# A change to a kernel

A Trainium2 kernel in raw Bass. Each change is traced through the code before it is run; then its result is given, and at the end why.

## The inputs

From the reference program:

~~~python
kernel_name = 'mk_adaln_ffn_d2_seqx_r4_cb9d26'
~~~

The reference program's inputs, by name, type and shape:

~~~text
x: float32 [4, 512, 256]
cond_8: float32 [4, 8]
L0_cond_weight: float32 [8, 256, 256]
L0_cond_mask: float32 [256, 256]
L0_cond_bias: float32 [256]
L0_ffn_router_w: float32 [8, 256]
L0_ffn_expert_weights: float32 [8, 256, 256]
L1_cond_W_base: float32 [256, 256]
L1_cond_b_base: float32 [256]
L1_cond_As: float32 [8, 16, 256]
L1_cond_Bs: float32 [8, 256, 16]
L1_ffn_gate_w: float32 [256, 8]
L1_ffn_exp_gate: float32 [8, 256, 352]
L1_ffn_exp_up: float32 [8, 256, 352]
L1_ffn_exp_down: float32 [8, 352, 256]
L1_ffn_sh_gate: float32 [2, 256, 352]
L1_ffn_sh_up: float32 [2, 256, 352]
L1_ffn_sh_down: float32 [2, 352, 256]
~~~

## The kernel

This version passes the check below. Parts that the changes do not touch are left out, as marked.

~~~python
from contextlib import ExitStack
import concourse.bass as bass
from concourse import mybir
ALU = mybir.AluOpType
ACT = mybir.ActivationFunctionType
AX = mybir.AxisListType
F32 = mybir.dt.float32
F16 = mybir.dt.float16
I32 = mybir.dt.int32
P = 128
HI, LO = 0, 1
PASSES = ((HI, HI), (LO, HI), (HI, LO))
SWB = 64.0
SH0 = SWB
SX = 8.0
SW = 64.0
SWC = 32.0
SH1 = SX * SWC
SA = 512.0
LORA_SCALE = 2.0
EPS_TOPK = 1e-6
FAR = 1e30
def build_program(nc, cond_gt, cond_er, xT, x, wc, mask, bias0, router, w0, wbase, bias1, lora_a, lora_b,
                  gate, w1, out):
    _, KT, N = xT.shape
    D = KT * P
    B = cond_er.shape[1]
    GH, _, TQ = wc.shape[1:4]
    Q = P // TQ
    E = gate.shape[2]
    S = N // B
    NT = N // P
    TPB = S // P
    PAIRS = E // 2
    PW = 2 * D
    NEXP, WE = w1.shape[1:]
    FT = 3
    F = (WE - FT * D) // (2 * KT)
    FS = [min(P, F - P * f) for f in range(FT)]
    SHARED = NEXP - E
    FLAT = NEXP * WE
    NP = NT
    PIECE = FLAT // NP
    SHARES = 8
    K_TOP = 2
    HALF = P // 2
    TILES = ((N * K_TOP + E * (HALF - 1)) // HALF + 1) // 2
    FULL = (N * K_TOP // HALF - E) // 2
    OWNERS = FULL + 2 * (TILES - FULL)
    PAD = E
    MIXED = TILES - FULL
    CYCLE = TILES // (MIXED + 1)
    TURNS = MIXED - 1
    TWO = NT // 2
    SF = SHARED * F
    REST = SF % P
    ST = SF // P + 1
    SR = [P] * (ST - 1) + [REST]
    DOWN_PASSES = [((HI, HI), (LO, HI), (HI, LO))] * (ST - 1) + [((HI, HI), (HI, LO))]
    EARLY = 3 * ST
    DOWN = {ST + 1: 0, EARLY - 1: 1, EARLY + 1: 2}
    WARM = 8
    SCALED = {EARLY + 1: (0, 1), EARLY + 3: (2,), B * ST - 1: (3,)}
    ROW = 2 * D
    DUMMY = 2 * P
    ENTRIES = K_TOP * NT
    w1_flat = w1.rearrange("p e w -> p (e w)")
    token_store = nc.dram_tensor("token_store", (N, ROW), F16).ap()
    results = nc.dram_tensor("results", (DUMMY + K_TOP * N, D), F32).ap()
    with ExitStack() as ctx:
        def sb(name, shape, dt, where=ctx):
            return where.enter_context(nc.sbuf_tensor(name, shape, dt))
        def sem(name):
            return ctx.enter_context(nc.semaphore(name))
        def flat(ap):
            return ap.rearrange("p a b -> p (a b)")
# ... lines 77 to 82 left out
        wls = sb("wls", [P, B, 2, KT, D], F16)
# ... lines 84 to 93 left out
        before = sb("before", [P, P], F16)
        ones16 = sb("ones16", [P, P], F16)
        lane16 = sb("lane16", [P, P], F16)
        tile16 = sb("tile16", [P, TILES], F16)
        order16 = sb("order16", [P, ENTRIES], F16)
        lane = sb("lane", [P, 1], F32)
        dummy = sb("spare", [P, TILES], F32)
        slot_hi = sb("slot_hi", [P, ENTRIES], F32)
        slot_lo = sb("slot_lo", [P, ENTRIES], F32)
        inv = sb("inv", [P, 2, TILES], F32)
        row_f = sb("row_f", [P, TILES], F32)
# ... lines 105 to 156 left out
        acts = sb("acts", [P, 2, ST, 2, S], F16)
        hot_lo = yg0[:].rearrange("p k t d -> p (k t d)").bitcast(F16).rearrange("p (n m) -> p n m", n=ENTRIES)
        hot_hi = wls[:].rearrange("p b a k d -> p (b a k d)")[:, 0:ENTRIES * 2 * TILES].rearrange(
            "p (n a i) -> p n a i", n=ENTRIES, a=2)
        wc_in = x1[:].rearrange("p a b -> p (a b)").rearrange("p (h k q w) -> p h k q w", h=GH, k=KT, q=TQ)
        w0_in = [w1s[:, hl, FLAT - (n + 1) * 2 * KT * PW:FLAT - n * 2 * KT * PW].bitcast(F32)
                 .rearrange("p (k w) -> p k w", k=KT) for hl in range(2) for n in range(2)]
        x_in = [w1s[:, hl, FLAT - 4 * KT * PW - (n + 1) * 2 * KT * S:FLAT - 4 * KT * PW - n * 2 * KT * S].bitcast(F32)
                .rearrange("p (k w) -> p k w", k=KT) for hl in range(2) for n in range(2)]
        YW = 2 * K_TOP * TPB * D
        yg = [yg0[:]] + [w1s[:, HI, FLAT - (n + 1) * YW:FLAT - n * YW].bitcast(F32)
                         .rearrange("p (k t d) -> p k t d", k=K_TOP, t=TPB) for n in range(B - 1)]
        bank = [ctx.enter_context(nc.psum_tensor(f"bank{i}", [P, 512], F32)) for i in range(8)]
        bank16 = [b[:].bitcast(F16) for b in bank]
        names = (
            "s_y",
            "s_mask",
            "s_small",
            "s_lw",
            "s_tok",
            "s_const",
            "s_pool",
            "s_dve",
            "s_warm",
            "s_mix",
            "s_mixed",
            "s_wacc",
            "s_rsp",
            "s_bsc",
            "s_h",
            "s_hhi",
            "s_hlo",
            "s_w0hi",
            "s_w0lo",
            "s_log",
            "s_lg",
            "s_exq",
            "s_exp",
            "s_r0",
            "s_bias",
            "s_ffn",
            "s_comb",
            "s_pchi",
            "s_pcsc",
            "s_pclo",
            "s_lbw",
            "s_lora",
            "s_wlf",
            "s_wlhi",
            "s_wllo",
            "s_tr",
            "s_trhi",
            "s_trlo",
            "s_rt",
            "s_rows",
            "s_sel",
            "s_rank",
            "s_idx",
            "s_ranked",
            "s_hot",
            "s_inv",
            "s_taken",
            "s_rowid",
            "s_gu",
            "s_sil",
            "s_prod",
            "s_ahi",
            "s_alo",
            "s_dn",
            "s_acc",
            "s_own_gu",
            "s_own_dn",
            "s_ra",
            "s_rx",
            "s_rg",
            "s_ru",
            "s_rsil",
            "s_rprod",
            "s_rhi",
            "s_rlo",
            "s_rc",
            "s_rcx",
            "s_rd",
            "s_ry",
            "s_w1",
            "s_scaled",
            "s_add1",
            "s_cmb",
            "s_out",
        )
        sm = {n: sem(n) for n in names}
        s_wc = [sem(f"s_wc{c}") for c in range(GH * KT)]
        s_x1 = [sem(f"s_x1{c}") for c in range(2)]
        s_xin = [sem(f"s_xin{c}") for c in range(B)]
        s_w0in = [sem(f"s_w0in{c}") for c in range(PAIRS)]
        s_piece = [sem(f"s_piece{c}") for c in range(NP)]
        s_row = [sem(f"s_row{c}") for c in range(2)]
        s_put = [sem(f"s_put{c}") for c in range(2)]
        s_yg = [sem(f"s_yg{c}") for c in range(B)]
        SMALL = 16 * 5
        PARTS = [slice(0, TPB), slice(TPB, NT)]
        ALL = slice(0, NT)
        block = ctx.enter_context(nc.Block())
        def w_gu(hl, k, g, f):
            full = SF - REST
            o = k * 2 * SF + (g * full + f * P if f < ST - 1 else 2 * full)
            return w1s[:, hl, o:o + (P if f < ST - 1 else 2 * REST)]
        def w_dn(hl, f):
            o = KT * 2 * SF + f * D
            return w1s[:, hl, o:o + D]
        def chunk(c, hl):
            return xs[:, c * TPB:(c + 1) * TPB, hl].rearrange("p t k n -> p k t n")
        def side(i):
            return i % 2
        def h_bank(i):
            return bank[(i + 4) % 6 if i < B * KT else 4 + i % 2]
        def turned():
            return bank[6][:, 0:2 * D].rearrange("p (t k n) -> p t k n", t=2, k=KT)
        def known(i):
            return not isinstance(i, int) or 0 <= i < TILES
        def again(i):
            return not isinstance(i, int) or i >= 2
        def mixed(i):
            return i % CYCLE == 0 and 0 < i < TILES
        def slot_tile(i):
            return FULL + i // CYCLE - 1 if mixed(i) else i - i // CYCLE
        def owner(i):
            return FULL + 2 * (i // CYCLE - 1) if mixed(i) else slot_tile(i)
        def landed(i, par):
            return i * 8 + (16 - 8 * par)
        def run_tiles(eng, step, ahead):
            for s in range(-2, 3):
                step(s, s % 2)
            pairs = (TILES - 3 - ahead) // 2
            with eng.Fori(0, pairs) as j:
                step(j * 2 + 3, 1)
                step(j * 2 + 4, 0)
            for s in range(3 + 2 * pairs, TILES + 1):
                step(s, s % 2)
        @block.sync
        def _(sp):
# ... lines 298 to 302 left out
            def load_x(c):
                sp.dma_start(x_in[c], xT[:, :, c * S:(c + 1) * S]).then_inc(s_xin[c], 16)
            def load_w0(j):
                sp.dma_start(w0_in[j], w0[:, :, j * PW:(j + 1) * PW]).then_inc(s_w0in[j], 16)
# ... lines 307 to 321 left out
            def keep(c):
                sp.wait_ge(sm["s_rows"], (c + 1) * TPB)
                sp.dma_start(token_store[c * S:(c + 1) * S, :].rearrange("(t p) w -> p t w", p=P),
                             xrow[:, c * TPB:(c + 1) * TPB]).then_inc(sm["s_tok"], 16)
# ... lines 326 to 360 left out
        def _(pool):
            done = [0]
            def link(ins):
                done[0] += 1
                ins.then_inc(sm["s_pool"], 1)
                pool.wait_ge(sm["s_pool"], done[0])
# ... lines 367 to 369 left out
            nc.gpsimd.iota(lane16[:], [[1, P]], base=0, channel_multiplier=0, allow_small_or_imprecise_dtypes=True)
            nc.gpsimd.iota(tile16[:], [[1, TILES]], base=0, channel_multiplier=0,
                           allow_small_or_imprecise_dtypes=True)
            nc.gpsimd.iota(order16[:], [[1, ENTRIES]], base=2, channel_multiplier=0,
                           allow_small_or_imprecise_dtypes=True)
            nc.gpsimd.iota(lane[:], [[0, 1]], base=0, channel_multiplier=1, allow_small_or_imprecise_dtypes=True)
            nc.gpsimd.iota(dummy[:], [[0, TILES // 2], [P, 2]], base=0, channel_multiplier=1,
                           allow_small_or_imprecise_dtypes=True)
# ... lines 378 to 384 left out
            link(nc.gpsimd.memset(ones16[:], 1.0))
            nc.gpsimd.affine_select(out=ident16[:], in_=ones16[:], compare_op=ALU.is_equal, fill=0.0, base=0,
                                    pattern=[[-1, P]], channel_multiplier=1)
            nc.gpsimd.affine_select(out=before[:], in_=ones16[:], compare_op=ALU.is_gt, fill=0.0, base=0,
                                    pattern=[[1, P]], channel_multiplier=-1).then_inc(sm["s_const"], 1)
            for i in range(NP):
                pool.wait_ge(sm["s_pcsc"], i + 1)
                for n in range(SHARES):
                    part = slice(n * PIECE // SHARES, (n + 1) * PIECE // SHARES)
                    at = slice(i * PIECE + part.start, i * PIECE + part.stop)
                    ins = nc.gpsimd.tensor_tensor(w1s[:, LO, at], piece[:, i % 2, part], w1s[:, HI, at], ALU.subtract)
                ins.then_inc(sm["s_pclo"], 1)
            pool.wait_ge(sm["s_tok"], 16 * B)
            pool.wait_ge(sm["s_rowid"], 1)
            def fetch(i):
                if i >= 2:
                    pool.wait_ge(sm["s_ra"], i - 1)
                pool.indirect_dma_start(rows[:, i % 2], None, token_store,
                                        bass.IndirectOffsetOnAxis(row_in[:, slot_tile(i):slot_tile(i) + 1], 0)
                                        ).then_inc(s_row[i % 2], 16)
            def put(i):
                pool.wait_ge(sm["s_ry"], i + 1)
                pool.indirect_dma_start(results,
                                        bass.IndirectOffsetOnAxis(row_out[:, slot_tile(i):slot_tile(i) + 1], 0),
                                        yb[:, i % 2], None).then_inc(s_put[i % 2], 16)
# ... lines 410 to 421 left out
        def _(act):
            def h_hi(layer, c):
                act.wait_ge(sm["s_bsc"], 1)
                for o in range(KT):
                    i = layer * B * KT + c * KT + o
                    act.wait_ge(sm["s_h"], i + 1)
                    nc.scalar.activation(hs[:, HI, o, c * S:(c + 1) * S], h_bank(i)[:], ACT.Identity,
                                         bias=b_sc[:, layer, o:o + 1]).then_inc(sm["s_hhi"], 1)
            def w0_hi(j):
                act.wait_ge(s_w0in[j], 16)
                nc.scalar.activation(w0s[:, HI, :, j * PW:(j + 1) * PW], w0_in[j], ACT.Copy,
                                     scale=SW).then_inc(sm["s_w0hi"], 1)
# ... lines 434 to 443 left out
            def exps(n, tiles, scale):
                act.wait_ge(sm["s_exq"], n + 1)
                nc.scalar.activation(ex[:, tiles], ex[:, tiles], ACT.Exp, scale=scale).then_inc(sm["s_exp"], 1)
# ... lines 447 to 456 left out
            def add_bias(t):
                nc.scalar.activation(x1[:, t], x1[:, t], ACT.Identity, bias=BIAS[:, t:t + 1]).then_inc(sm["s_bias"], 1)
            def tr_hi(m):
                act.wait_ge(sm["s_tr"], m + 1)
                nc.scalar.activation(xs[:, 2 * m:2 * m + 2, HI], turned(), ACT.Copy, scale=SX).then_inc(sm["s_trhi"], 1)
            def copy_rows(c, tiles=(0, TPB - 1)):
                for t in range(c * TPB + tiles[0], c * TPB + tiles[1] + 1):
                    act.wait_ge(sm["s_rt"], t + 1)
                    nc.scalar.activation(xrow[:, t], bank16[4 + t % 2][:, 0:2 * D],
                                         ACT.Copy).then_inc(sm["s_rows"], 1)
            def split_piece(i):
                act.wait_ge(s_piece[i], 16)
                nc.scalar.activation(w1s[:, HI, i * PIECE:(i + 1) * PIECE], piece[:, i % 2], ACT.Copy,
                                     scale=SW).then_inc(sm["s_pchi"], 1)
                act.wait_ge(sm["s_pchi"], i + 1)
                nc.scalar.activation(piece[:, i % 2], piece[:, i % 2], ACT.Copy, scale=SW).then_inc(sm["s_pcsc"], 1)
            def wl_hi(b):
                act.wait_ge(sm["s_wlf"], b + 1)
                nc.scalar.activation(flat(wls[:, b, HI]), wl[:, b % 2], ACT.Copy).then_inc(sm["s_wlhi"], 1)
# ... lines 476 to 499 left out
            def shared_act(i):
                c, f, p = i // ST, i % ST, side(i)
                M = SR[f]
# ... lines 503 to 519 left out
            for i in range(EARLY):
                shared_act(i)
                if i == ST + 1:
                    exps(2, ALL, 1.0 / (SH1 * SW))
            def step(s, par):
                i, q = s + 1, 1 - par
                if known(i):
# ... lines 527 to 541 left out
            act.wait_ge(sm["s_prod"], EARLY)
            run_tiles(act, step, 1)
            act.wait_ge(sm["s_rprod"], TILES)
            for i in range(EARLY, B * ST):
# ... lines 546 to 553 left out
        def _(dve):
            done = [0]
            def link(ins):
                done[0] += 1
                ins.then_inc(sm["s_dve"], 1)
                dve.wait_ge(sm["s_dve"], done[0])
            def h_lo(layer, c):
                for o in range(KT):
                    i = layer * B * KT + c * KT + o
                    dve.wait_ge(sm["s_hhi"], i + 1)
                    nc.vector.scalar_tensor_tensor(hs[:, LO, o, c * S:(c + 1) * S], h_bank(i)[:],
                                                   b_sc[:, layer, o:o + 1], hs[:, HI, o, c * S:(c + 1) * S],
                                                   ALU.add, ALU.subtract).then_inc(sm["s_hlo"], 1)
            def masked(b):
                dve.wait_ge(sm["s_mixed"], b + 1)
                nc.vector.scalar_tensor_tensor(wacc[:, b], bank[b][:], SWB, mask_in[:], ALU.mult,
                                               ALU.mult).then_inc(sm["s_wacc"], 1)
            def w0_lo(j):
                dve.wait_ge(sm["s_w0hi"], j + 1)
                cols = slice(j * PW, (j + 1) * PW)
                nc.vector.scalar_tensor_tensor(w0s[:, LO, :, cols], w0_in[j], SW, w0s[:, HI, :, cols],
                                               ALU.mult, ALU.subtract).then_inc(sm["s_w0lo"], 1)
# ... lines 576 to 578 left out
            dve.wait_ge(sm["s_y"], 16)
            nc.vector.tensor_tensor(mix[:], stack[:].unsqueeze(1).to_broadcast([P, GH * B, Q]),
                                    ycol[:].unsqueeze(2).to_broadcast([P, GH * B, Q]),
                                    ALU.mult).then_inc(sm["s_mix"], 1)
            dve.wait_ge(sm["s_mask"], 16)
# ... lines 584 to 596 left out
            def each(a, tiles):
                return a[:, tiles].unsqueeze(2).to_broadcast([P, tiles.stop - tiles.start, E])
            def per_expert(a):
                return a.unsqueeze(1).to_broadcast([P, NT, E])
            def top(src, best, onehot, tiles):
                h = tiles.stop - tiles.start
                link(nc.vector.tensor_reduce(best[:, tiles], src, AX.X, ALU.max))
                link(nc.vector.tensor_tensor(t1[:, tiles], src, each(best, tiles), ALU.is_equal))
                link(nc.vector.tensor_tensor(t1[:, tiles], t1[:, tiles],
                                             rank_e[:].unsqueeze(1).to_broadcast([P, h, E]), ALU.mult))
                link(nc.vector.tensor_reduce(K1[:, tiles], t1[:, tiles], AX.X, ALU.max))
                link(nc.vector.tensor_tensor(onehot[:, tiles], t1[:, tiles], each(K1, tiles), ALU.is_equal))
            def largest(tiles):
                top(lg[:, tiles], M1, oh1, tiles)
                nc.vector.tensor_tensor(ex[:, tiles], lg[:, tiles], each(M1, tiles),
                                        ALU.subtract).then_inc(sm["s_exq"], 1)
            def second(tiles):
                link(nc.vector.scalar_tensor_tensor(t2[:, tiles], oh1[:, tiles], -FAR, lg[:, tiles], ALU.mult, ALU.add))
                top(t2[:, tiles], M2, oh2, tiles)
                link(nc.vector.tensor_tensor(t1[:, tiles], oh1[:, tiles], oh2[:, tiles], ALU.add))
            def shares0(part, tiles):
                dve.wait_ge(sm["s_exp"], part + 1)
                link(nc.vector.tensor_tensor(t1[:, tiles], ex[:, tiles], t1[:, tiles], ALU.mult))
                link(nc.vector.tensor_reduce(S2[:, tiles], t1[:, tiles], AX.X, ALU.add))
# ... lines 621 to 629 left out
                nc.vector.scalar_tensor_tensor(BIAS[:, tiles], S2[:, tiles], SH0 * SW, SUM[:, tiles], ALU.mult,
                                               ALU.mult).then_inc(sm["s_r0"], 1)
            def take_logits(layer, part, tiles):
                dve.wait_ge(sm["s_log"], 5 if layer else 2 * part + 1)
                at = bank[6 + layer][:, tiles.start * E:tiles.stop * E].rearrange("p (t e) -> p t e", e=E)
                ins = nc.vector.tensor_copy(lg[:, tiles], at)
                ins.then_inc(sm["s_lg"], 1)
                dve.wait_ge(sm["s_lg"], 2 * layer + part + 1)
            dve.wait_ge(sm["s_const"], 1)
            take_logits(0, 0, PARTS[0])
# ... lines 640 to 646 left out
            def tr_lo(m):
                dve.wait_ge(sm["s_trhi"], m + 1)
                nc.vector.scalar_tensor_tensor(xs[:, 2 * m:2 * m + 2, LO], turned(), SX, xs[:, 2 * m:2 * m + 2, HI],
                                               ALU.mult, ALU.subtract).then_inc(sm["s_trlo"], 1)
            def lora_scaled(b):
                if b >= 2:
                    dve.wait_ge(sm["s_lora"], b - 1)
                nc.vector.tensor_scalar(lbw[:, b % 2], lb[:], ercol[:, b:b + 1], LORA_SCALE * SWC, ALU.mult,
                                        ALU.mult).then_inc(sm["s_lbw"], 1)
            def wl_sum(b):
                dve.wait_ge(sm["s_lora"], b + 1)
                nc.vector.scalar_tensor_tensor(wl[:, b % 2], wb_in[:], SWC, bank[7][:], ALU.mult,
                                               ALU.add).then_inc(sm["s_wlf"], 1)
                if b + 1 < B:
                    lora_scaled(b + 1)
            def wl_lo(b):
                dve.wait_ge(sm["s_wlhi"], b + 1)
                nc.vector.tensor_tensor(flat(wls[:, b, LO]), wl[:, b % 2], flat(wls[:, b, HI]),
                                        ALU.subtract).then_inc(sm["s_wllo"], 1)
# ... lines 666 to 703 left out
                    second(PARTS[1])
            def shares1():
                dve.wait_ge(sm["s_exp"], 3)
                link(nc.vector.tensor_tensor(t1[:], oh1[:], oh2[:], ALU.add))
                link(nc.vector.tensor_tensor(t1[:], ex[:], t1[:], ALU.mult))
                link(nc.vector.tensor_reduce(S2, t1[:], AX.X, ALU.add))
                link(nc.vector.reciprocal(REC, S2))
                link(nc.vector.tensor_scalar(REC, REC, 1.0 / (SA * SW), None, ALU.mult))
                link(nc.vector.tensor_tensor(coef[:], t1[:], each(REC, ALL), ALU.mult))
                link(nc.vector.tensor_tensor(t1[:], oh1[:], coef[:], ALU.mult))
                link(nc.vector.tensor_reduce(W1, t1[:], AX.X, ALU.add))
                link(nc.vector.tensor_tensor(t1[:], oh2[:], coef[:], ALU.mult))
                nc.vector.tensor_reduce(W2, t1[:], AX.X, ALU.add).then_inc(sm["s_w1"], 1)
                dve.wait_ge(sm["s_w1"], 1)
            def groups():
                dve.wait_ge(sm["s_rank"], 1)
                link(nc.vector.tensor_scalar(cnt[:], bank[6][:, NT * E:NT * E + E], float(HALF - 1), None, ALU.add))
                nc.vector.tensor_scalar(whole[:], cnt[:], 7, None, ALU.arith_shift_right)
                link(nc.vector.tensor_scalar(cnt[:], cnt[:], 6, None, ALU.arith_shift_right))
                nc.vector.tensor_scalar(scan[:, 0, PAD:PAD + E], whole[:], 2.0, None, ALU.mult)
                link(nc.vector.scalar_tensor_tensor(scan[:, 0, PAD + E:], whole[:], -2.0, cnt[:], ALU.mult, ALU.add))
                for a, b, d in ((0, 1, 1), (1, 2, 2), (2, 1, 4), (1, 2, 8)):
                    link(nc.vector.tensor_tensor(scan[:, b, PAD:], scan[:, a, PAD:], scan[:, a, PAD - d:PAD - d + 2 * E],
                                                 ALU.add))
            def jumps(step):
                rank = bank[6][:, 0:NT * E].rearrange("p (t e) -> p t e", t=NT)
                if step == 0:
                    nc.vector.tensor_scalar(room[:], whole[:], float(P), None, ALU.mult)
                    link(nc.vector.tensor_tensor(base[:].rearrange("p a e -> p (a e)"), scan[:, 2, PAD:],
                                                 scan[:, 0, PAD:], ALU.subtract))
                    link(nc.vector.tensor_tensor(jump[:], base[:, 1], base[:, 0], ALU.subtract))
                    link(nc.vector.scalar_tensor_tensor(jump[:], jump[:], float(HALF), room[:], ALU.mult,
                                                        ALU.subtract))
                if step == 1:
                    nc.vector.scalar_tensor_tensor(t2[:], per_expert(base[:, 0]), float(HALF), rank, ALU.mult, ALU.add)
                    link(nc.vector.tensor_tensor(t1[:], rank, per_expert(room[:]), ALU.is_ge))
                    link(nc.vector.tensor_tensor(t1[:], t1[:], per_expert(jump[:]), ALU.mult))
                    nc.vector.tensor_tensor(t2[:], t2[:], t1[:], ALU.add).then_inc(sm["s_ranked"], 1)
                    dve.wait_ge(sm["s_ranked"], 1)
            def slots(step):
                if step == 0:
                    link(nc.vector.tensor_tensor(t1[:], oh1[:], t2[:], ALU.mult))
                    link(nc.vector.tensor_reduce(W1, t1[:], AX.X, ALU.add))
                if step == 1:
                    link(nc.vector.tensor_tensor(t1[:], oh2[:], t2[:], ALU.mult))
                    link(nc.vector.tensor_reduce(W2, t1[:], AX.X, ALU.add))
                    link(nc.vector.tensor_copy(idx[:], st[:, 7:9]))
                    link(nc.vector.tensor_scalar(idx[:], idx[:], 7, None, ALU.arith_shift_right))
                    link(nc.vector.tensor_copy(slot_hi[:], idx[:].rearrange("p k t -> p (k t)")))
                    link(nc.vector.scalar_tensor_tensor(slot_lo[:], slot_hi[:], -float(P),
                                                        st[:, 7:9].rearrange("p k t -> p (k t)"), ALU.mult, ALU.add))
            def hot_lanes(k):
                dve.wait_ge(sm["s_pclo"], NP)
                for n in range(k * ENTRIES // 8, (k + 1) * ENTRIES // 8):
                    nc.vector.tensor_scalar(hot_lo[:, n], lane16[:], slot_lo[:, n:n + 1], None, ALU.is_equal)
            def hot_tiles(step):
                shape = [P, ENTRIES, TILES]
                if step == 0:
                    link(nc.vector.tensor_tensor(hot_hi[:, :, 1], tile16[:].unsqueeze(1).to_broadcast(shape),
                                                 slot_hi[:].unsqueeze(2).to_broadcast(shape), ALU.is_equal))
                if step == 1:
                    nc.vector.tensor_scalar(hot_hi[:, :, 0], hot_hi[:, :, 1], lane[:, 0:1], None, ALU.mult)
                if step == 2:
                    nc.vector.tensor_tensor(hot_hi[:, :, 1], hot_hi[:, :, 1],
                                            order16[:].unsqueeze(2).to_broadcast(shape),
                                            ALU.mult).then_inc(sm["s_hot"], 1)
            def slot_tokens():
                dve.wait_ge(sm["s_inv"], 1)
                nc.vector.tensor_copy(inv[:].rearrange("p a i -> p (a i)"), bank[7][:, 0:2 * TILES]
                                      ).then_inc(sm["s_taken"], 1)
                dve.wait_ge(sm["s_taken"], 1)
                link(nc.vector.scalar_tensor_tensor(row_f[:], inv[:, 1], float(P), inv[:, 0], ALU.mult, ALU.add))
                link(nc.vector.scalar_tensor_tensor(aux_f[:], inv[:, 1], 0.0, dummy[:], ALU.is_equal, ALU.mult))
                link(nc.vector.tensor_tensor(row_out[:], row_f[:], aux_f[:], ALU.add))
                link(nc.vector.tensor_scalar(aux_f[:], inv[:, 1], NT + 1.5, -float(N), ALU.is_gt, ALU.mult))
                link(nc.vector.scalar_tensor_tensor(row_f[:], row_f[:], -float(DUMMY), aux_f[:], ALU.add, ALU.add))
                nc.vector.tensor_scalar(row_in[:], row_f[:], 0.0, None, ALU.max).then_inc(sm["s_rowid"], 1)
            def tile_experts(step):
                if step == 0:
                    link(nc.vector.tensor_tensor(tile_no[:], tile_no[:],
                                                 scan[0:1, 2, PAD:].unsqueeze(1).to_broadcast([1, OWNERS, 2 * E]),
                                                 ALU.is_ge))
                    return
                if step == 1:
                    link(nc.vector.tensor_reduce(tef[:], tile_no[:], AX.X, ALU.add))
                    return
                link(nc.vector.tensor_scalar(odd[:], tef[:], E - 0.5, -float(E * WE), ALU.is_gt, ALU.mult))
                link(nc.vector.tensor_scalar(tef[:], tef[:], float(2 * E - 1), float(WE), ALU.min, ALU.mult))
                link(nc.vector.tensor_tensor(tef[:], tef[:], odd[:], ALU.add))
                link(nc.vector.tensor_scalar(te[:], tef[:], float(SHARED * WE), None, ALU.add))
                by, full = CYCLE - 1, te[:, owner(2):owner(2) + (CYCLE - 1) * (TURNS + 1)]
                full = full.rearrange("p (j n) -> p j n", n=by)
                half = te[:, FULL:FULL + 2 * MIXED].rearrange("p (j n) -> p j n", n=2)
                nc.vector.tensor_copy(te7[:, :, 0:by], full[:, 0:TURNS])
                nc.vector.tensor_copy(te7[:, :, by:CYCLE + 1], full[:, 1:TURNS + 1, 0:2])
                nc.vector.tensor_copy(te7[:, :, CYCLE + 1], half[:, 0:TURNS, 0])
                nc.vector.tensor_copy(te7[:, :, CYCLE + 2], half[:, 1:MIXED, 0]).then_inc(sm["s_idx"], 1)
            def combine(t):
                c, q = t // TPB, t % TPB
                dve.wait_ge(sm["s_add1"], t + 1)
                nc.vector.scalar_tensor_tensor(x1[:, t], yg[c][:, 1, q], W2[:, t:t + 1], x1[:, t],
                                               ALU.mult, ALU.add).then_inc(sm["s_cmb"], 1)
            def shared_dve(i, between=None):
                c, f, p = i // ST, i % ST, side(i)
                M = SR[f]
                up = bank[2 * p + 1][0:M] if f < ST - 1 else bank[2 * p][0:M]
                dve.wait_ge(sm["s_sil"], i + 1)
                if i >= 2:
                    dve.wait_ge(sm["s_alo"], i - 1)
                    dve.wait_ge(sm["s_ahi"], i - 1)
                nc.vector.scalar_tensor_tensor(prod[0:M, p], up, SA / (SH1 * SW), sil[0:M, p], ALU.mult,
                                               ALU.mult).then_inc(sm["s_prod"], 1)
                if i == 1:
                    h_lo(1, B - 1)
                if between is not None:
                    between()
                dve.wait_ge(sm["s_ahi"], i + 1)
                low = acts[:, c % 2, f, LO] if f < ST - 1 else acts[REST:2 * REST, c % 2, f, HI]
                nc.vector.tensor_tensor(low, prod[0:M, p], acts[0:M, c % 2, f, HI],
                                        ALU.subtract).then_inc(sm["s_alo"], 1)
            def accumulate(c, tiles=()):
                if c == B - 1:
                    dve.wait_ge(sm["s_cmb"], NT)
                for q in range(TPB):
                    t = c * TPB + q
                    if c == 0:
                        hot_lanes(q + 1)
                    dve.wait_ge(sm["s_dn"], t + 1)
                    nc.vector.scalar_tensor_tensor(x1[:, t], bank[4 + q][:, 0:D], 1.0 / (SA * SW), x1[:, t],
                                                   ALU.mult, ALU.add).then_inc(sm["s_acc"], 1)
                    if tiles:
                        combine(tiles[q])
            tr_lo(TWO - 1)
            between = {5: lambda: jumps(0), 6: lambda: slots(0), 7: lambda: hot_lanes(0), 8: lambda: hot_lanes(5),
                       9: lambda: hot_lanes(6), 10: lambda: hot_lanes(7), 11: lambda: hot_tiles(1),
                       14: lambda: tile_experts(0), 15: lambda: tile_experts(1), 16: lambda: tile_experts(2)}
            for i in range(EARLY):
                shared_dve(i, between.get(i))
                if i == 2:
                    take_logits(1, 0, ALL)
                    largest(ALL)
                    second(ALL)
                    nc.vector.tensor_copy(sel16[:, NT:], t1[:]).then_inc(sm["s_sel"], 1)
                if i == 4:
                    groups()
                if i == 5:
                    jumps(1)
                if i == 6:
                    slots(1)
                if i == 9:
                    hot_tiles(0)
                if i == 11:
                    hot_tiles(2)
                if i == 12:
                    slot_tokens()
                if i in DOWN:
                    accumulate(DOWN[i])
            def step(s, par):
                i, q = s - 1, 1 - par
                if known(i):
                    dve.wait_ge(sm["s_rc"], i + 1)
                    if again(i):
                        dve.wait_ge(sm["s_rd"], i - 1)
                    n = FT - 1
                    nc.vector.tensor_copy(aT[:, q, 0:n].rearrange("p f a n -> p (f a n)").bitcast(F32),
                                          bank[5][:, 0:n * P])
                    nc.vector.tensor_copy(aT[0:FS[n], q, n].rearrange("p a n -> p (a n)").bitcast(F32),
                                          bank[5][0:FS[n], n * P:FT * P]).then_inc(sm["s_rcx"], 1)
                i = s + 2
                if known(i):
                    dve.wait_ge(sm["s_ra"], i + 1)
                    if again(i):
                        dve.wait_ge(sm["s_ru"], i - 1)
                    nc.vector.tensor_copy(rT[:, par].rearrange("p a k n -> p (a k n)").bitcast(F32),
                                          bank[4][:, 0:D]).then_inc(sm["s_rx"], 1)
                i = s + 1
                if known(i):
                    dve.wait_ge(sm["s_ru"], i + 1)
                    dve.wait_ge(sm["s_rsil"], i + 1)
                    nc.vector.scalar_tensor_tensor(prod[:, q, 0:F], bank[2 * q + 1][:, 0:F], SA / (SH1 * SW),
                                                   sil[:, q, 0:F], ALU.mult, ALU.mult).then_inc(sm["s_rprod"], 1)
                    dve.wait_ge(sm["s_rhi"], i + 1)
                    nc.vector.tensor_tensor(ract[:, q, LO], prod[:, q, 0:F], ract[:, q, HI],
                                            ALU.subtract).then_inc(sm["s_rlo"], 1)
            dve.wait_ge(sm["s_ahi"], EARLY)
            run_tiles(dve, step, 2)
            shares1()
            t = 0
            for i in range(EARLY, B * ST):
                shared_dve(i)
                if i in DOWN:
                    accumulate(DOWN[i], range(TPB))
                    t = TPB
                elif TPB <= t < 2 * TPB:
                    combine(t)
                    combine(t + 1)
                    t += 2
            for t in range(t, NT):
                combine(t)
            accumulate(B - 1)
        @block.tensor
        def _(pe):
            def group(out_ap, terms, s=None):
                for i, (l, r) in enumerate(terms):
                    mm = nc.tensor.matmul(out_ap, l, r, start=(i == 0), stop=(i == len(terms) - 1))
                if s is not None:
                    mm.then_inc(sm[s], 1)
                return mm
            def pair(outs, upper, lower, s):
                for i in range(len(upper)):
                    for out_ap, terms in zip(outs, (upper, lower)):
                        l, r = terms[i]
                        mm = nc.tensor.matmul(out_ap, l, r, start=(i == 0), stop=(i == len(terms) - 1))
                mm.then_inc(sm[s], 1)
# ... lines 918 to 930 left out
            def project0(c):
                for o in range(KT):
                    i = c * KT + o
                    if i >= 6:
                        pe.wait_ge(sm["s_hlo"], i - 5)
                    group(h_bank(i)[:], [(wacc[:, c, k * D + o * P:k * D + (o + 1) * P], x_in[c][:, k])
                                         for k in range(KT)], "s_h")
            def project1(c):
                for o in range(KT):
                    i = B * KT + c * KT + o
                    pe.wait_ge(sm["s_hlo"], i - 1)
                    group(h_bank(i)[:].rearrange("p (t n) -> p t n", n=P),
                          [(wls[:, c, a, k, o * P:(o + 1) * P], xs[:, c * TPB:(c + 1) * TPB, b, k])
                           for k in range(KT) for a, b in PASSES], "s_h")
            def logits(layer, c):
                pe.wait_ge(sm["s_hlo"], (layer * B + c + 1) * KT)
                for t in range(c * TPB, (c + 1) * TPB):
                    mm = group(bank[6 + layer][:, t * E:(t + 1) * E],
                               [(hs[:, a, k, t * P:(t + 1) * P], rs[:, layer, b, k, :])
                                for k in range(KT) for a, b in PASSES])
                if c % 2 == 1 or (layer == 0 and c == 0):
                    mm.then_inc(sm["s_log"], 1)
# ... lines 953 to 960 left out
            def lora(b):
                pe.wait_ge(sm["s_lbw"], b + 1)
                if b >= 1:
                    pe.wait_ge(sm["s_wlf"], b)
                for k in range(KT):
                    mm = nc.tensor.matmul(bank[7][:, k * D:(k + 1) * D], la[:, k * P:(k + 1) * P], lbw[:, b % 2],
                                          start=True, stop=True)
                mm.then_inc(sm["s_lora"], 1)
            def transposes(m):
                pe.wait_ge(sm["s_comb"], (m + 1) * 2 * E)
                if m == 0:
                    pe.wait_ge(sm["s_bias"], 2)
                    pe.wait_ge(sm["s_lg"], 2)
                else:
                    pe.wait_ge(sm["s_trlo"], m)
                for a in range(2):
                    for k in range(KT):
                        o = (a * KT + k) * P
                        mm = nc.tensor.transpose(bank[6][:, o:o + P], x1[:, 2 * m + a, k * P:(k + 1) * P], ident[:])
                mm.then_inc(sm["s_tr"], 1)
            def token_rows(c, tiles):
                for t in range(c * TPB + tiles[0], c * TPB + tiles[1] + 1):
                    if t >= c * TPB + 2:
                        pe.wait_ge(sm["s_rows"], t - 1)
                    for a in range(2):
                        for k in range(KT):
                            o = (a * KT + k) * P
                            mm = nc.tensor.transpose(bank16[4 + t % 2][:, o:o + P], hs[:, a, k, t * P:(t + 1) * P],
                                                     ident16[:])
                    mm.then_inc(sm["s_rt"], 1)
            def layer1_input(c):
                pe.wait_ge(sm["s_trlo"], (c + 1) * TPB // 2)
                pe.wait_ge(sm["s_wllo"], c + 1)
                if c >= 1:
                    pe.wait_ge(sm["s_rows"], c * TPB)
                project1(c)
# ... lines 997 to 1018 left out
                            layer1_input(c)
                        if j == 2:
                            pe.wait_ge(sm["s_hlo"], (B + c + 1) * KT)
                            token_rows(c, (0, 1))
                        if j == 3:
                            if m == 3:
                                pe.wait_ge(sm["s_wlf"], B)
                            logits(1, c)
                            token_rows(c, (2, 3))
            def down(c, parts=(range(ST),)):
                for part in parts:
                    pe.wait_ge(sm["s_alo"], c * ST + part[-1] + 1)
                    for q in range(TPB):
                        if part[0] == 0:
                            if c == 0:
                                pe.wait_ge(sm["s_rows"], NT)
                                pe.wait_ge(sm["s_ranked"], 1)
                            else:
                                pe.wait_ge(sm["s_acc"], (c - 1) * TPB + q + 1)
                                if q == TPB - 1:
                                    pe.wait_ge(sm["s_taken"], 1)
                        for f in part:
                            for n, (a, b) in enumerate(DOWN_PASSES[f]):
                                mm = nc.tensor.matmul(bank[4 + q][:, 0:D],
                                                      acts[:, c % 2, f, a, q * P:(q + 1) * P], w_dn(b, f),
                                                      start=(f == 0 and n == 0), stop=(f == ST - 1 and n == 1))
                        if part[-1] == ST - 1:
                            mm.then_inc(sm["s_dn"], 1)
            def gate_up(i, between=None):
                c, f, p = i // ST, i % ST, side(i)
                if i == 0:
                    pe.wait_ge(sm["s_pclo"], -(-SHARED * WE // PIECE))
                if i >= 2:
                    pe.wait_ge(sm["s_prod"], i - 1)
                else:
                    pe.wait_ge(sm["s_comb"], NT * E - 4 + 4 * i)
                for g in range(2 if f < ST - 1 else 1):
                    if g and between is not None:
                        transposes(between)
                    mm = group(bank[2 * p + g][0:P if f < ST - 1 else 2 * REST],
                               [(w_gu(a, k, g, f), hs[:, b, k, c * S:(c + 1) * S])
                                for k in range(KT) for a, b in PASSES])
                mm.then_inc(sm["s_gu"], 1)
            def ranks():
                pe.wait_ge(sm["s_sel"], 1)
                sel = sel16[:].rearrange("p t e -> p (t e)")
                nc.tensor.matmul(bank[6][:, 0:NT * E], before[:], sel[:, NT * E:], start=True, stop=False)
                for d in range(1, NT):
                    nc.tensor.matmul(bank[6][:, 0:NT * E], ones16[:], sel[:, (NT - d) * E:(2 * NT - d) * E],
                                     start=False, stop=(d == NT - 1))
                for t in range(NT, 2 * NT):
                    mm = nc.tensor.matmul(bank[6][:, NT * E:NT * E + E], ones16[:], sel[:, t * E:(t + 1) * E],
                                          start=(t == NT), stop=(t == 2 * NT - 1))
                mm.then_inc(sm["s_rank"], 1)
            def inverse():
                pe.wait_ge(sm["s_hot"], 1)
                pe.wait_ge(sm["s_acc"], TPB)
                for n in range(ENTRIES):
                    mm = nc.tensor.matmul(bank[7][:, 0:2 * TILES], hot_lo[:, n],
                                          hot_hi[:, n].rearrange("p a i -> p (a i)"),
                                          start=(n == 0), stop=(n == ENTRIES - 1))
                mm.then_inc(sm["s_inv"], 1)
            def experts(ap):
                return nc.values_load_multi_w_load_instructions(
                    ap, engines=(nc.tensor.engine,), min_val=SHARED * WE, max_val=(NEXP - 1) * WE,
                    skip_runtime_bounds_check_because="the table's entries are clamped where it is made")[1]
            for i in range(EARLY):
                if i == EARLY - 1:
                    pe.wait_ge(sm["s_idx"], 1)
                    places = experts(te[0:1, 0:4]) + experts(te[0:1, FULL:FULL + 1])
                gate_up(i, TWO - 1 if i == 0 else None)
                if i == 1:
                    layer1_input(B - 1)
                if i == 2:
                    logits(1, B - 1)
                if i == 3:
                    token_rows(B - 1, (0, 1))
                if i == 4:
                    token_rows(B - 1, (2, 3))
                    ranks()
                if i == 12:
                    inverse()
                if i in DOWN:
                    down(DOWN[i])
            def step(s, par, down_at, gate_at, down_own=None, gate_own=None):
                q = 1 - par
                i = s + 2
                if known(i):
                    pe.wait_ge(s_row[par], landed(i, par))
                    if isinstance(i, int) and i == 1:
                        pe.wait_ge(sm["s_rx"], i)
                    for a in range(2):
                        for k in range(KT):
                            o = (a * KT + k) * P
                            mm = nc.tensor.transpose(bank16[4][:, o:o + P], rows[:, par, o:o + P], ident16[:])
                    mm.then_inc(sm["s_ra"], 1)
                i = s - 1
                if known(i):
                    pe.wait_ge(sm["s_rcx"], i + 1)
                    if again(i):
                        pe.wait_ge(sm["s_ry"], i - 1)
                    if down_own is None:
                        group(bank[6 + q][:, 0:D],
                              [(aT[0:FS[f], q, f, a], w1s[0:FS[f], b, bass.ds(down_at + (KT * 2 * F + f * D), D)])
                               for f in range(FT) for a, b in PASSES], "s_rd")
                    else:
                        pe.wait_ge(sm["s_own_dn"], down_own)
                        pair((bank[6 + q][0:HALF, 0:D], bank[6 + q][HALF:P, 0:D]),
                             [(aT[0:FS[f], q, f, a, 0:HALF],
                               w1s[0:FS[f], b, bass.ds(down_at + (KT * 2 * F + f * D), D)])
                              for f in range(FT) for a, b in PASSES],
                             [(aT[0:FS[f], q, f, a, HALF:P], own_dn[0:FS[f], b, f * D:(f + 1) * D])
                              for f in range(FT) for a, b in PASSES], "s_rd")
                i = s
                if known(i):
                    pe.wait_ge(sm["s_rlo"], i + 1)
                    for f in range(FT):
                        for a in range(2):
                            o = (2 * f + a) * P
                            mm = nc.tensor.transpose(bank16[5][0:FS[f], o:o + P],
                                                     ract[:, par, a, f * P:f * P + FS[f]], ident16[:])
                    mm.then_inc(sm["s_rc"], 1)
                i = s + 2
                if known(i):
                    pe.wait_ge(sm["s_rx"], i + 1)
                    if gate_own is not None:
                        pe.wait_ge(sm["s_own_gu"], gate_own)
                    for g, done in enumerate(("s_rg", "s_ru")):
                        if gate_own is None:
                            group(bank[2 * par + g][:, 0:F],
                                  [(rT[:, par, a, k], w1s[:, b, bass.ds(gate_at + (k * 2 + g) * F, F)])
                                   for k in range(KT) for a, b in PASSES], done)
                        else:
                            pair((bank[2 * par + g][0:HALF, 0:F], bank[2 * par + g][HALF:P, 0:F]),
                                 [(rT[:, par, a, k, 0:HALF], w1s[:, b, bass.ds(gate_at + (k * 2 + g) * F, F)])
                                  for k in range(KT) for a, b in PASSES],
# ... lines 1155 to 1157 left out
            for s in range(-2, 3):
                step(s, s % 2, places[owner(s - 1)] if s >= 1 else None, places[-1 if mixed(s + 2) else owner(s + 2)],
                     gate_own=16 if mixed(s + 2) else None)
            with pe.Fori(0, TURNS) as j:
                d0, d1, d3, g1, g2, d2, g3 = experts(te7[0:1, bass.ds(j, 1), :].rearrange("p a b -> p (a b)"))
                step(j * CYCLE + 3, 1, d0, d3)
                step(j * CYCLE + 4, 0, d1, g1)
                step(j * CYCLE + 5, 1, d2, g2, down_own=j * 16 + 16)
                step(j * CYCLE + 6, 0, d3, g3, gate_own=j * 16 + 32)
            last = slice(owner(TILES - CYCLE - 2), FULL)
            places = experts(te[0:1, last])
            low = experts(te[0:1, OWNERS - 2:OWNERS - 1])
            for s in range(3 + CYCLE * TURNS, TILES + 1):
                step(s, s % 2, low[0] if mixed(s - 1) else places[owner(s - 1) - last.start],
                     places[owner(s + 2) - last.start] if known(s + 2) else None,
                     down_own=16 * MIXED if mixed(s - 1) else None)
# ... lines 1174 to 1185 left out
def kernel(x, cond_8, L0_cond_weight, L0_cond_mask, L0_cond_bias, L0_ffn_router_w, L0_ffn_expert_weights,
# ... lines 1187 to 1190 left out
    from concourse.bass_utils import run_bass_kernel_spmd
    Bb, S, D = x.shape
    N, KT = Bb * S, D // P
    E, R, _ = L1_cond_As.shape
    F = L1_ffn_exp_gate.shape[2]
    TQ = 4
    def by_k(a):
        return np.ascontiguousarray(a.reshape(KT, P, -1).transpose(1, 0, 2))
    def swiglu_rows(wg, wu, wd):
        n = wg.shape[0]
        gu = np.concatenate([wg, wu], axis=2).reshape(n, KT, P, 2 * F).transpose(2, 0, 1, 3).reshape(P, n, -1)
        ft = -(-F // P)
        dn = np.zeros((n, ft * P, D), wd.dtype)
        dn[:, :F] = wd
        dn = dn.reshape(n, ft, P, D).transpose(2, 0, 1, 3).reshape(P, n, -1)
        return np.concatenate([gu, dn], axis=2)
    def side_by_side(wg, wu, wd):
        g, u = (w.transpose(1, 0, 2).reshape(D, -1) for w in (wg, wu))
        full = g.shape[1] // P * P
        gu = np.concatenate([g[:, :full], u[:, :full], u[:, full:], g[:, full:]], axis=1)
        dn = np.zeros((full + P, D), wd.dtype)
        dn[:g.shape[1]] = wd.reshape(-1, D)
        dn[g.shape[1]:] = dn[full:g.shape[1]]
        return np.concatenate([w.reshape(-1, P, w.shape[1]).transpose(1, 0, 2).reshape(P, -1)
                               for w in (gu, dn)], axis=1)
    x = np.asarray(x)
# ... lines 1217 to 1220 left out
    ins = {
# ... lines 1222 to 1236 left out
        "gate": by_k(c(L1_ffn_gate_w)),
        "w1": np.ascontiguousarray(np.concatenate([shared, routed], axis=1).reshape(P, -1, routed.shape[1] // E)),
    }
    nc = bacc.Bacc("TRN2", target_bir_lowering=False, num_devices=1)
    aps = {n: nc.dram_tensor(n, a.shape, mybir.dt.from_np(a.dtype), kind="ExternalInput").ap()
           for n, a in ins.items()}
    out = nc.dram_tensor("out", (P, N // P, D), F32, kind="ExternalOutput").ap()
# ... lines 1244 to 1247 left out
~~~

## The check

Each version is built for the chip and then run in the instruction-level simulator with its race detector on. The run must end, and the outputs must be finite and agree with the reference within bounds. A version can fail by a data race, a semaphore race, a deadlock, NaN or inf, wrong values, a read of memory that it has not written, or a refusal by the build. The simulator fills memory that was never written with NaN and refuses most reads of bytes that still belong to an earlier tile. The race detector takes semaphore waits and drains, with what follows from them, as order. Queue order serves between TensorE's matmuls and transposes, except in the row-tile case below; on another engine it does not order a compute instruction's write after an earlier compute instruction's read, whatever the distance. It also counts as data races, when nothing orders them, two engines on one PSUM bank and 32-partition quadrant, reads included; two matmuls from different row tiles of one tiling mode into one bank and quadrant; and two Pool instructions in which different Q7 cores both read or both write the same 16 partitions, the cores being counted from each operand's start partition. A wait on an engine's compute instruction covers its earlier compute instructions. Most reads of SBUF or PSUM bytes last written under another tensor's name are refused, padding included.

## Change 1, to the kernel above

~~~diff
--- before.py
+++ after.py
@@ -213,6 +213,7 @@
             "s_rank",
             "s_idx",
             "s_ranked",
+            "s_even",
             "s_hot",
             "s_inv",
             "s_taken",
@@ -756,16 +757,21 @@
                 dve.wait_ge(sm["s_pclo"], NP)
                 for n in range(k * ENTRIES // 8, (k + 1) * ENTRIES // 8):
                     nc.vector.tensor_scalar(hot_lo[:, n], lane16[:], slot_lo[:, n:n + 1], None, ALU.is_equal)
-            def hot_tiles(step):
-                shape = [P, ENTRIES, TILES]
+            def hot_tiles(step, part=0):
+                n = slice(part * NT, (part + 1) * NT)
+                shape = [P, NT, TILES]
                 if step == 0:
-                    link(nc.vector.tensor_tensor(hot_hi[:, :, 1], tile16[:].unsqueeze(1).to_broadcast(shape),
-                                                 slot_hi[:].unsqueeze(2).to_broadcast(shape), ALU.is_equal))
+                    nc.vector.tensor_tensor(hot_hi[:, n, 1], tile16[:].unsqueeze(1).to_broadcast(shape),
+                                            slot_hi[:, n].unsqueeze(2).to_broadcast(shape),
+                                            ALU.is_equal).then_inc(sm["s_even"], 1)
                 if step == 1:
-                    nc.vector.tensor_scalar(hot_hi[:, :, 0], hot_hi[:, :, 1], lane[:, 0:1], None, ALU.mult)
+                    dve.wait_ge(sm["s_even"], 2)
+                    nc.vector.tensor_scalar(hot_hi[:, :, 0], hot_hi[:, :, 1], lane[:, 0:1], None,
+                                            ALU.mult).then_inc(sm["s_even"], 1)
                 if step == 2:
-                    nc.vector.tensor_tensor(hot_hi[:, :, 1], hot_hi[:, :, 1],
-                                            order16[:].unsqueeze(2).to_broadcast(shape),
+                    dve.wait_ge(sm["s_even"], 3)
+                    nc.vector.tensor_tensor(hot_hi[:, n, 1], hot_hi[:, n, 1],
+                                            order16[:, n].unsqueeze(2).to_broadcast(shape),
                                             ALU.mult).then_inc(sm["s_hot"], 1)
             def slot_tokens():
                 dve.wait_ge(sm["s_inv"], 1)
@@ -827,16 +833,19 @@
                 for q in range(TPB):
                     t = c * TPB + q
                     if c == 0:
-                        hot_lanes(q + 1)
+                        hot_lanes(2 * q)
+                        if q < TPB - 1:
+                            hot_lanes(2 * q + 1)
                     dve.wait_ge(sm["s_dn"], t + 1)
                     nc.vector.scalar_tensor_tensor(x1[:, t], bank[4 + q][:, 0:D], 1.0 / (SA * SW), x1[:, t],
                                                    ALU.mult, ALU.add).then_inc(sm["s_acc"], 1)
                     if tiles:
                         combine(tiles[q])
             tr_lo(TWO - 1)
-            between = {5: lambda: jumps(0), 6: lambda: slots(0), 7: lambda: hot_lanes(0), 8: lambda: hot_lanes(5),
-                       9: lambda: hot_lanes(6), 10: lambda: hot_lanes(7), 11: lambda: hot_tiles(1),
-                       14: lambda: tile_experts(0), 15: lambda: tile_experts(1), 16: lambda: tile_experts(2)}
+            between = {5: lambda: jumps(0), 6: lambda: slots(0), 7: lambda: hot_tiles(0, 0), 8: lambda: hot_lanes(7),
+                       9: lambda: hot_tiles(0, 1), 10: lambda: hot_tiles(1), 11: lambda: hot_tiles(2, 0),
+                       12: lambda: hot_tiles(2, 1), 13: lambda: tile_experts(0), 14: lambda: tile_experts(1),
+                       15: lambda: tile_experts(2)}
             for i in range(EARLY):
                 shared_dve(i, between.get(i))
                 if i == 2:
@@ -850,11 +859,7 @@
                     jumps(1)
                 if i == 6:
                     slots(1)
-                if i == 9:
-                    hot_tiles(0)
-                if i == 11:
-                    hot_tiles(2)
-                if i == 12:
+                if i == 13:
                     slot_tokens()
                 if i in DOWN:
                     accumulate(DOWN[i])
@@ -1071,7 +1076,7 @@
                                           start=(t == NT), stop=(t == 2 * NT - 1))
                 mm.then_inc(sm["s_rank"], 1)
             def inverse():
-                pe.wait_ge(sm["s_hot"], 1)
+                pe.wait_ge(sm["s_hot"], 2)
                 pe.wait_ge(sm["s_acc"], TPB)
                 for n in range(ENTRIES):
                     mm = nc.tensor.matmul(bank[7][:, 0:2 * TILES], hot_lo[:, n],
@@ -1096,7 +1101,7 @@
                 if i == 4:
                     token_rows(B - 1, (2, 3))
                     ranks()
-                if i == 12:
+                if i == 13:
                     inverse()
                 if i in DOWN:
                     down(DOWN[i])
~~~

### Trace

1. The diff, in order.
 - Names: one semaphore, `s_even`.
 - `hot_tiles(step, part)`: steps 0 and 2 work on 16-entry slices of `hot_hi`, `slot_hi` and `order16`. The link in step 0 becomes `s_even` increments, with waits for 2 and 3. `s_hot` is incremented by each half.
 - `accumulate(0)`: runs `hot_lanes(2q)`, and `hot_lanes(2q+1)` for q<3.
 - `between`: keys 7 to 15 are rearranged.
 - After-body: `hot_tiles` calls removed, and `slot_tokens` moves from i=12 to i=13.
 - PE: `inverse` waits `s_hot` 2 and is issued at i=13.

2. Constants. `turned()` with two-tile shape and h banks of 512 columns give D=256, KT=2, S=512 and TPB=4. `SCALED` names batches 0 to 3, so B=4, N=2048, NT=16 and ENTRIES=32. The scan with shifts up to 8 over 2E gives E=8. TILES = (4600//64+1)//2 = 36, FULL=28, MIXED=8, CYCLE=4. The passing code's `between` key 16 must run, and `hot_lanes(0)` at 7 precedes 1 to 4 in `accumulate(0)` and 5 at 8. This fits ST=6, EARLY=18 and DOWN={7:0, 17:1, 19:2}.

3. Semaphore space. `names` grows from 74 to 75. The listed arrays add 2+4+4+16+2+2+4 = 34 plus GH*KT. With `PAIRS`=4 and a small GH this stays below the 256 on the core that the Trainium skill (the overview page) gives, of which some are reserved.

4. Shapes. Part 0 gives `n`=0:16 and part 1 gives 16:32. `hot_hi[:, n, 1]` is [128,16,36], `tile16` broadcasts to [128,16,36], and `slot_hi[:, n].unsqueeze(2)` is [128,16,1] broadcast likewise. `order16[:, n]` matches. All operands are SBUF from partition 0, legal on VectorE. The two halves cover all 32 entries in steps 0 and 2; step 1 takes all entries in one instruction. Values equal those of the whole-array version.

5. Coverage of `hot_lanes`. In `accumulate(0)`: q=0 runs 0,1; q=1 runs 2,3; q=2 runs 4,5; q=3 runs 6. Key 8 runs 7. Each call does four entries, so 0..31 are written once each. Every call starts with `dve.wait_ge(sm["s_pclo"], NP)`, so the first write into `yg0` is still behind that wait, although `hot_lanes(0)` has moved. `slot_lo` was linked at the end of `slots(1)`, which runs after body 6, before `accumulate(0)` at 7.

6. Does `hot_tiles(0, 0)` at key 7 read `slot_hi` too early? `slots(1)` runs after `shared_dve(6)` and links the `slot_hi` copy, then `slot_lo`. Key 7 comes next. `tile16` comes from a Pool iota before `s_const`, which DVE waited for before `take_logits(0, 0, ...)`. Both inputs are visible.

7. Does the earlier write to `hot_hi` hit live `wls` bytes? `hot_hi` takes 32*2*36 = 2304 fp16 of `wls`. Each batch takes 2*2*256 = 1024, so batches 0, 1 and part of 2 are overlaid; batch 3 starts at 3072. Part 0 covers 0..1151. The readers are `project1(0..2)` on PE. At i=1, `h_lo(1, B - 1)` waits `s_hhi` 16, which ACT gives after `s_h` 16 from PE, and that covers all `project1` matmuls. `wl_lo`'s own reads and writes on DVE precede many links (`groups`, `slots`). ACT's `wl_hi` writes were waited for through `s_wlhi`. The missing `s_pclo` wait before key 7 concerns `yg0`, not `wls`. The write is ordered.

8. `s_even` by hand. Key 7: 1. Key 9: 2. Key 10 waits for 2, so both halves are written before step 1 reads `[:, :, 1]`; it then increments to 3. Key 11 waits for 3, so step 1's read is done before step 2 part 0 overwrites. Key 12 waits for 3 again, already met, and writes the other slice. Only DVE increments it, and the wait for 2 comes before the third increment is issued, so no wait can be met by a different set of increments.

9. `s_hot`: key 11 gives 1, key 12 gives 2. `inverse` waits for 2, the total. A wait on DVE's instruction covers its earlier ones, so `hot_lo` from `hot_lanes(7)` at key 8 and step 1's column are covered too.

10. Deadlock at `inverse`? PE issues `gate_up(12)`, `gate_up(13)` (needs `s_prod` 12), then waits `s_hot` 2. DVE reaches key 12 after `s_sil` 13, which depends on `s_gu` 13 from `gate_up(12)`. Nothing behind the wait is needed. `s_acc` 4 comes from `accumulate(0)` at i=7, fed by `down(0)` at i=7. On DVE, `slot_tokens` after body 13 waits `s_inv`; body 13 needs `s_gu` 14 from `gate_up(13)`, issued ahead of `inverse`. No cycle appears. The inside of `shared_act` is partly left out; its visible call order is unchanged.

11. Bank 7. `inverse` writes columns 0:72 after `s_acc` 4, so DVE's read of `bank[7]` for q=3 is finished. `down(1)` at i=17 waits `s_taken` 1 for q=3; that arrives after body 13. Does any other user fall in i=12..17? `gate_up` uses banks 0 to 3, `logits` ran at i=2. No collision.

12. `tile_experts` moves to keys 13, 14, 15. Step 0 now precedes `slot_tokens`. It reads `scan[0:1, 2, PAD:]`, linked in `groups` at i=4, and `tile_no`, and shares no named buffer with `slot_tokens` (`bank[7]`, `inv`, `row_f`, `dummy`, `aux_f`, `row_out`, `row_in`). Steps 1 and 2 follow linked writes. `s_idx` rises at 15, and PE needs it at i=17.

13. Did the removed link in step 0 protect something else? `acts` for c=2 is rewritten from i=12; DVE already waited `s_dn` 4 at i=7 for `down(0)`. `prod` reuse is behind `s_alo` and `s_ahi` at i-1. `x1` updates in `accumulate(0)` are followed by the links in `tile_experts` and `slot_tokens`, long before `combine`. `done` is counted dynamically, so a link fewer shifts nothing.

14. Late reuse of `yg0`: Pool cannot fetch before `s_rowid`, which follows `s_inv`, so gathers built on those results come after the last read of `hot_lo`. DVE's later writes do not touch it.

15. Weighing: no fault was found. The riskiest new access is the in-place write in step 2 against step 1's read of the same column, closed by `dve.wait_ge(sm["s_even"], 3)`; next is the earlier overlay of `wls`, closed by the `s_hhi` wait in `h_lo(1, B - 1)`. The forecast is a pass.

Verdict before the run: it passes the check (chance of passing: 93 in 100).

### Result

The version passed the check.

## Why change 1 passed

A near version failed with a data race:

~~~text
RaceCondition: Single-core race (core 0)
WRITE(wls) without proper synchronization with prior op READ(wls) which is DVE instruction #328, but this WRITE is only synchronized with DVE instructions through #327.
Prior Instruction I-1901 : DVE TensorScalarPtr wait:S[s_even]>=2 out=[dt.float16@wls_set:[[4096, 128], [72, 32], [1, 36]]] in=[dt.float16@wls_set+36:[[4096, 128], [72, 32], [1, 36]], dt.float32@lane_set:[[1, 128], [1, 1]]] op0=AluOpType.mult reverse0=False op1=AluOpType.bypass reverse1=False apply_transpose=False is_tensor_scalar_addr=False is_scalar_tensor_tensor=False is_tensor_tensor_scan=False negate_second_output=False 
[cut]
~~~

From that version to this one:

~~~diff
--- before.py
+++ after.py
@@ -767,6 +767,8 @@
                 if step == 1:
                     dve.wait_ge(sm["s_even"], 2)
-                    nc.vector.tensor_scalar(hot_hi[:, :, 0], hot_hi[:, :, 1], lane[:, 0:1], None, ALU.mult)
+                    nc.vector.tensor_scalar(hot_hi[:, :, 0], hot_hi[:, :, 1], lane[:, 0:1], None,
+                                            ALU.mult).then_inc(sm["s_even"], 1)
                 if step == 2:
+                    dve.wait_ge(sm["s_even"], 3)
                     nc.vector.tensor_tensor(hot_hi[:, n, 1], hot_hi[:, n, 1],
                                             order16[:, n].unsqueeze(2).to_broadcast(shape),
~~~

The place most easily broken is the in-place write of step 2. `hot_tiles(1)`, at key 10, reads `hot_hi[:, :, 1]`, and `hot_tiles(2, 0)`, at key 11, overwrites half of that column. Both are DVE instructions, but the check says that on this engine queue order "does not order a write after an earlier read, whatever the distance".

In the passing version step 1 ends in `ALU.mult).then_inc(sm["s_even"], 1)` and step 2 starts with `dve.wait_ge(sm["s_even"], 3)`. The count 3 needs both step 0 halves and the read. The near version lacks these two pieces. Its message names the step 1 instruction, #328, reading `wls` at offset 36 with shape [72, 32], [1, 36], and says that the later write is synchronized only through #327.

Instruction #327 is likely the `prod` write of body 10: `dve.wait_ge(sm["s_ahi"], i + 1)` in that body reaches it through ACT, but not the read issued after it. The cut message does not print the write. It is likely part 0, since body 12 waits `s_alo` 11, an increment issued after the read, before part 1. Before the change the same read at key 11 was followed by step 2 after the body, where `shared_dve(11)` had just issued a later DVE instruction but had not waited for it. Nothing in `hot_tiles` itself ordered that pair in the older kernel.

On a chip. No chip run of this version is shown, and a pass in the simulator leaves that open.

The trace in hindsight. The forecast was right. Step 15 decided it, and named the pair that the near version's message reports. Step 8 had counted it: key 10 raises `s_even` to 3 and key 11 waits for 3. The message's row of 4096, stride 72, count 32 and width 36 confirm the sizes of steps 2 and 7: `wls` row 4096, ENTRIES 32, TILES 36. The semaphore total of step 3, 74 to 75 names, recounts correctly. Step 10 rests partly on `shared_act`, whose body is partly left out, and step 12 on buffers declared in left-out lines; the pass closes both doubts for the simulator only.

To carry over. When a whole-array DVE read is followed by an in-place DVE overwrite of the same column, check that the read itself, or a DVE compute instruction issued after it, increments a semaphore and that the overwrite waits for that count, directly or through another engine that has waited for it, or that an explicit drain stands between them, since a wait for the inputs of the read does not cover the read.
